# A change to a kernel

A Trainium2 kernel in Tile. Each change is traced through the code before it is run; then its result is given, and at the end why.

## The inputs

The reference program's inputs, by name, type and shape:

~~~text
x: float32 [8, 128, 36, 36]
L0_conv_c0: float32 [1, 128, 1, 1]
L0_conv_w_x: float32 [128, 128, 1, 1]
L0_conv_b_x: float32 [128]
L0_conv_w_qx: float32 [128, 128, 3, 3]
L0_conv_w_qc: float32 [128, 128, 3, 3]
L0_conv_w_kx: float32 [128, 128, 3, 3]
L0_conv_w_kc: float32 [128, 128, 3, 3]
L0_conv_w_vx: float32 [128, 128, 3, 3]
L0_conv_w_vc: float32 [128, 128, 3, 3]
L0_conv_w_z: float32 [128, 256, 1, 1]
L0_conv_b_z: float32 [128]
L0_conv_w_n: float32 [128, 256, 1, 1]
L0_conv_b_n: float32 [128]
L0_conv_w_h: float32 [128, 384, 1, 1]
L0_conv_b_h: float32 [128]
L0_conv_w_o: float32 [128, 128, 1, 1]
L0_conv_b_o: float32 [128]
L1_attn_mask: bool [4, 512]
L1_attn_Wq: float32 [128, 128]
L1_attn_bq: float32 [128]
L1_attn_Wk: float32 [128, 128]
L1_attn_bk: float32 [128]
L1_attn_w: float32 [128]
L1_attn_bw: float32 [1]
L1_ffn_gate_w: float32 [64, 128]
L1_ffn_gate_b: float32 [64]
L1_ffn_weight1: float32 [64, 129, 512]
L1_ffn_weight2: float32 [64, 513, 128]
~~~

## The kernel

This version passes the check below. Parts that the changes do not touch are left out, as marked.

~~~python
from collections import deque
from contextlib import ExitStack
import concourse.bass as bass
import concourse.tile as tile
from concourse import mybir
from concourse.masks import make_identity
from concourse._compat import with_exitstack
F32 = mybir.dt.float32
AF = mybir.ActivationFunctionType
ALU = mybir.AluOpType
AX = mybir.AxisListType
NB, C, H, W = 8, 128, 36, 36
N = H * W
HV, WV = H - 2, W - 2
HW = W // 2
D = HV * WV
CH = 432
NCH = N // CH
RC = H // NCH
T = 108
NT = N // T
TPC = CH // T
KT = [(j, min(128, N - j)) for j in range(0, N, 128)]
NKT = len(KT)
REM = KT[-1][1]
DT = 116
DTILES = [(o, min(DT, D - o)) for o in range(0, D, DT)]
NDT = len(DTILES)
KROWS = [(0, 12), (12, 11), (23, 11)]
G = 32
E, HID, O = 64, 512, 128
NHC = HID // 128
EG = 4
NGR = E // EG
NF = 8
FIVES = 4 * 5 * (NF // 2)
SLOTS = []
# ... lines 38 to 42 left out
NP = len(SLOTS)
IN_TURN = [m + i for m in range(NF // 2) for i in (0, NF // 2)]
LAG = 3
SHIFT = 6.5
DVE_PAIRS = (1, 4, 7, 10)
TURNS = (2, 5, 8, 11)
NEXT_AT = {k: IN_TURN[i : i + 2] for k, i in zip(TURNS, (1, 3, 5, 7))}
PACE = 400
HALVES = [slice(0, 64), slice(64, 128)]
REM_BANKS = [[(q + i, rows) for i in range(2) for rows in HALVES] for q in (0, 2)]
REM_BANKS.append([(NF // 2 + i, slice(0, 128)) for i in range(4)])
REM_SLOTS = [REM_BANKS[:2], REM_BANKS[2:]]
# ... lines 55 to 83 left out
):
# ... lines 85 to 87 left out
    const = ctx.enter_context(tc.tile_pool(name="const", bufs=1))
    small = ctx.enter_context(tc.tile_pool(name="small", bufs=3))
    dram = ctx.enter_context(
        tc.tile_pool(name="dram", bufs=1, space=bass.MemoryType.DRAM)
    )
    def loaded(ap, name, pool=const, tag=None):
        t = pool.tile(list(ap.shape), F32, tag=tag or name, name=name)
        nc.sync.dma_start(t, ap)
        return t
    kd = [dram.tile([NKT, 128, NF * 128], F32, tag=f"kd{b % 2}", name=f"kd{b}") for b in range(NB)]
    tokd = [dram.tile([N, C], F32, tag=f"tokd{b % 2}", name=f"tokd{b}") for b in range(NB)]
    t2d = [dram.tile([C, N], F32, tag=f"t2d{b}", name=f"t2d{b}") for b in range(NB)]
    gd = [dram.tile([E, N], F32, tag=f"gd{b}", name=f"gd{b}") for b in range(NB)]
    pooled_s = const.tile([128, E * NB + 32 - NB], F32, tag="pooled", name="pooled")
    nc.gpsimd.memset(pooled_s[:, E * NB :], 0.0)
    pooled = pooled_s[:, : E * NB].rearrange("p (e b) -> p e b", b=NB)
    ident = const.tile([128, 128], F32, tag="ident", name="ident")
    make_identity(nc, ident)
    with ExitStack() as loop, ExitStack() as score:
        def pool(name, bufs, stack=loop, side="left", space=bass.MemoryType.SB):
            return stack.enter_context(
                tc.tile_pool(name=name, bufs=bufs, side=side, space=space)
            )
# ... lines 111 to 123 left out
        def big_tile(name):
            return big.tile([128, NT * 128], F32, tag="big", name=name)
        def chunk_tile(name):
            return chunks.tile([128, CH], F32, tag="chunk", name=name)
        def aux(name):
            return ps_n.tile([128, 512], F32, tag="n", name=name)
        xs = {}
        def load_x(b):
            xs[b] = big_tile(f"x{b}")
            nc.sync.dma_start(xs[b][:, :N], x[b])
        raw_taps, turned_taps = {}, {}
        def load_raw_taps(w, name):
            h = big_tile(name)[:, : 12 * C].rearrange("p (y j c) -> p y j c", y=3, j=4)
            g = w.rearrange("i (y x) o -> i y x o", x=3)
            g1 = chunk_tile("g1")[:, : 3 * C].rearrange("p (y c) -> p y c", y=3)
            nc.sync.dma_start(h[:, :, 0, :], g[:, :, 0, :])
            nc.sync.dma_start(h[:, :, 3, :], g[:, :, 2, :])
            nc.sync.dma_start(g1, g[:, :, 1, :])
            raw_taps[name] = (h, g1)
# ... lines 143 to 157 left out
        bw_s = const.tile([128, 1], F32, tag="bw", name="bw_s")
# ... lines 159 to 161 left out
        eps = const.tile([128, 1], F32, tag="eps", name="eps")
        nc.gpsimd.memset(eps, 1e-5)
        ones = const.tile([128, 128], F32, tag="ones", name="ones")
        nc.gpsimd.memset(ones, 1.0)
        gavg = const.tile([C, C], F32, tag="gavg", name="gavg")
# ... lines 167 to 176 left out
        pairs = const.tile([128, 2, 2], F32, tag="pairs", name="pairs")
# ... lines 178 to 182 left out
        by_key = const.tile([128, 2, REM], F32, tag="by_key", name="by_key")
# ... lines 184 to 187 left out
        xpad = one.tile([C, H + 2, W + 2], F32, tag="xpad", name="xpad")
        nc.gpsimd.memset(xpad, 0.0)
        xwin = one.tile([C, 4, (H + 2) * HW], F32, tag="xwin", name="xwin")
        for r in (0, H + 1):
            nc.gpsimd.memset(xwin[:, :, r * HW : (r + 1) * HW], 0.0)
        hb = const.tile([C, 1], F32, tag="hb", name="hb")
        def context():
# ... lines 195 to 201 left out
            vc = small.tile([C, 1], F32, tag="vc", name="vc")
# ... lines 203 to 208 left out
        LNEXP = "natural_log_exp_and_others"
        nc.scalar.preload_act_table_set(LNEXP)
        def rsqrt(dst, var):
            nc.scalar.activation(dst, var, AF.Ln, bias=eps[: var.shape[0]])
            nc.scalar.activation(dst, dst, AF.Exp, scale=-0.5)
        TAKE = (False, 0)
        def step(rest=1):
            return (False, rest)
        def matmuls(rest=0):
            return (True, rest)
        behind = [0]
        def bmm(out, lhsT, rhs, **kw):
            behind[0] += max(out.free_size(), 128) + 20
            mm(out, lhsT, rhs, **kw)
        def turned_to(out, in_, identity):
            behind[0] += 148
            nc.tensor.transpose(out, in_, identity)
        def conv_turns(taps, rows, y0, dst, inner):
# ... lines 227 to 229 left out
            for j in range(4):
# ... lines 231 to 237 left out
                for (t0, cols), used in ((even, j < 3), (odd, j > 0)):
                    if used:
                        d = dst[:, :, cols]
                        m = ps[:, :, t0 : t0 + d.shape[-1]]
                        if j == 0 or (j == 1 and cols is odd[1]):
                            nc.vector.tensor_copy(d, m)
                        elif j == 2 and cols is odd[1]:
                            nc.vector.tensor_sub(d, d, m)
                        else:
                            nc.vector.tensor_add(d, m, d)
                yield matmuls()
        def turn_taps(name, eng):
            h, g1 = raw_taps[name]
            half = chunk_tile("half")[:, : 3 * C].rearrange("p (y c) -> p y c", y=3)
            eng.tensor_add(half, h[:, :, 0, :], h[:, :, 3, :])
            eng.tensor_scalar(half, half, 0.5, None, ALU.mult)
            eng.tensor_scalar(g1, g1, 0.5, None, ALU.mult)
            eng.tensor_add(h[:, :, 1, :], half, g1)
            eng.tensor_sub(h[:, :, 2, :], half, g1)
            turned_taps[name] = dram.tile([C, 12 * C], F32, tag=name, name=f"{name}_d")
            nc.sync.dma_start(turned_taps[name], h.rearrange("p y j c -> p (y j c)"))
        def load_taps(name):
            if name in raw_taps:
                return raw_taps.pop(name)[0]
            t = big_tile(name)[:, : 12 * C]
            nc.sync.dma_start(t, turned_taps[name])
            return t.rearrange("p (y j c) -> p y j c", y=3, j=4)
        taps = {}
        def normal(b):
# ... lines 267 to 272 left out
            st = small.tile([C, NCH, 6], F32, tag="gn_st", name="gn_st")
# ... lines 274 to 276 left out
            mv = small.tile([C, 2], F32, tag="gn_mv", name="gn_mv")
# ... lines 278 to 282 left out
            gm = small.tile([C, 1], F32, tag="gm", name="gm")
            nc.vector.tensor_copy(gm, pm[:, :1])
            dev = small.tile([C, 1], F32, tag="dev", name="dev")
# ... lines 286 to 293 left out
            rs = small.tile([C, 1], F32, tag="gn_rs", name="gn_rs")
# ... lines 295 to 304 left out
            bxn = small.tile([C, 1], F32, tag="bxn", name="bxn")
# ... lines 306 to 326 left out
        def grid(t, width):
            return t.rearrange("p (a b) -> p a b", b=width)
        def conv_keys(b):
            k = convolved["k"] = big_tile("k0")
            if b == 0:
                taps["k"] = load_taps("wk_t")
            for r0, nr in KROWS:
                yield from conv_turns(
                    taps["k"], (r0, nr), 1, grid(k[:, r0 * WV : (r0 + nr) * WV], WV), True
                )
        def tanh_parts(h):
            def exp():
                nc.scalar.activation(h, h, AF.Exp, scale=2.0)
            def log():
                nc.scalar.activation(h, h, AF.Ln, bias=ones[:, 0:1])
            def share():
                nc.scalar.activation(h, h, AF.Exp, scale=-1.0)
                nc.gpsimd.tensor_scalar(h, h, -2.0, 1.0, ALU.mult, ALU.add)
            return exp, log, share
        def layer0(b):
            r = xs[b][:, :N]
            k = convolved.pop("k")
            while gates:
                yield step()
# ... lines 351 to 378 left out
            for c in range(NCH):
                cols = slice(c * CH, (c + 1) * CH)
                q = chunk_tile("q0")
                for says in conv_turns(wq_t, (c * RC, RC), 0, grid(q, W), False):
                    yield says
                    if late and says == TAKE:
                        late.popleft()()
                yield matmuls(1)
# ... lines 387 to 389 left out
                def total(j):
                    n = DTILES[j][1]
                    of = ex[0] if j == 1 else tot
                    nc.gpsimd.tensor_add(tot[:n], of[:n], ex[j][:n])
# ... lines 394 to 441 left out
            if b == 0:
                return
            while late:
                yield step(1)
# ... lines 446 to 457 left out
        def signs():
            sign = big_tile("sign")[:, : NF * 128]
            nc.gpsimd.memset(sign, 0.0)
            for n, first, half in ((5, 0, sign[:, : NF * 64]), (6, FIVES, sign[:, NF * 64 :])):
                groups = NF * 64 >> n
                for r in range(n):
                    v = half.rearrange("p (g h b l) -> p g h b l", g=groups, b=2, l=2**r)
                    for bit, value in ((0, -1.0), (1, 1.0)):
# ... lines 466 to 470 left out
                        )
            return sign
        feat = {}
        def features(sign):
            for name, wt_s in zip(("a_q", "a_k"), w_in):
# ... lines 476 to 481 left out
                a = const.tile([C, NF * 128], F32, tag=name, name=name)
# ... lines 483 to 488 left out
            wb = small.tile([128, 2], F32, tag="wb", name="wb")
# ... lines 490 to 497 left out
            cs_s = const.tile([128, NF], F32, tag="cs", name="cs_s")
            fb_s = const.tile([128, NF], F32, tag="fb", name="fb_s")
# ... lines 500 to 502 left out
            absw = small.tile([128, 1], F32, tag="absw", name="absw")
# ... lines 504 to 509 left out
            eb_s = const.tile([128, 1], F32, tag="eb", name="eb_s")
# ... lines 511 to 513 left out
        def tokens(b):
            r = xs.pop(b)
            tok = big_tile("tok")[:, : NKT * C].rearrange("p (t c) -> p t c", c=C)
            st = small.tile([128, NKT, 6], F32, tag="ln_st", name="ln_st")
            mv = small.tile([128, NKT, 2], F32, tag="ln_mv", name="ln_mv")
# ... lines 519 to 550 left out
            rs = small.tile([128, NKT], F32, tag="ln_rs", name="ln_rs")
# ... lines 552 to 584 left out
            xr = two.tile([128, C + 1], F32, tag="xr", name="xr")
# ... lines 586 to 588 left out
        def first_tokens(c, hp):
            r = xs[0][:, :N]
            if c == 0:
                xh = big_tile("xh")[:, : NKT * (C + 1)].rearrange("p (t c) -> p t c", c=C + 1)
                nc.gpsimd.memset(xh[:, :, C : C + 1], 1.0)
                xr = two.tile([128, C + 1], F32, tag="xr", name="xr")
# ... lines 595 to 608 left out
            for some in ([(0, 1, 2)], [(3, 4, 5)], [(6, 7, 8), (9, 10)])[c]:
# ... lines 610 to 615 left out
                st = small.tile([128, 3, 6], F32, tag="ln_st", name="ln_st")
                mv = small.tile([128, 3, 2], F32, tag="ln_mv", name="ln_mv")
# ... lines 618 to 637 left out
                rs = small.tile([128, 3], F32, tag="ln_rs", name="ln_rs")[:, : len(some)]
# ... lines 639 to 655 left out
            if c == NCH - 1:
                xs.pop(0)
                for i in range(TPC):
                    nc.sync.dma_start(xr[32 * i : 32 * i + REM], xh[:REM, NKT - 1, :])
        def keys(b, tiles):
            xT = prepared[b][1]
            yield matmuls(1)
            for t in tiles:
                o, n = KT[t]
                first = (b, t) == (0, order[0])
                if first:
                    kf_of[0] = kfp.tile([128, NF, 128], F32, tag="kf", name="kf")
                for q0 in (0, NF // 2):
# ... lines 669 to 676 left out
                    else:
                        ks = kstp.tile([128, NF // 2, 128], F32, tag="ks", name="ks")
# ... lines 679 to 692 left out
        def query_block(b, c, q, qf):
            xT = prepared[b][1]
            pq = aux("pq1")
            bmm(pq[:, :CH], feat["a_q"][:, q * 128 : (q + 1) * 128], xT[:, c * CH : (c + 1) * CH],
               start=True, stop=True)
            yield TAKE
            nc.scalar.activation(qf[:, 0, :], pq[:, :CH], AF.Exp, bias=feat["fb_s"][:, q : q + 1])
            nc.gpsimd.tensor_scalar(
                qf[:, 1, :], qf[:, 0, :], feat["cs_s"][:, q : q + 1], None, ALU.mult
            )
            yield matmuls()
# ... lines 704 to 720 left out
        def weigh(pa, i, some, es, xh, xr):
            for j in some:
                if j < NKT - 1:
                    e, v = es[j][:, i * T : (i + 1) * T], xh[:, j, :]
                else:
                    rows = slice(32 * i, 32 * i + REM)
                    e, v = es[j][rows, :T], xr[rows]
                bmm(pa, e, v, start=(j == some[0]), stop=(j == some[-1]))
        def attend(b, c, es):
            xh, _, xr = prepared[b]
            if c == 0:
                t2 = big_tile("t2").rearrange("p (t c) -> p t c", c=128)
                mv = two.tile([T, NT, 2], F32, tag="t2_mv", name="t2_mv")
# ... lines 734 to 738 left out
            for i, at in enumerate(own):
                if i in early:
                    parts, sums = (order[NKT - 2 :],), early[i]
                else:
                    parts = (range(6), range(6, NKT))
                    sums = two.tile([T, C + 1], F32, tag="sums", name="sums")
# ... lines 745 to 752 left out
                inv = small.tile([T, 1], F32, tag="inv", name="inv")
# ... lines 754 to 757 left out
                st = small.tile([T, 6], F32, tag="t2_st", name="t2_st")
# ... lines 759 to 761 left out
            if c == NCH - 1:
                prepared.pop(b)
            if b == NB - 1:
                yield from gate_logits(b, [c])
        def gating(b):
            yield from gate_logits(b, range(NCH))
            yield from gate_tokens(b)
        logits = {}
        def gate_logits(b, chunks):
            t2, mv = attended[b]
            if b not in logits:
                logits[b] = (
                    big_tile("probs")[:E],
                    small.tile([E, NCH], F32, tag="mx", name="mx"),
# ... lines 776 to 779 left out
            rs = small.tile([T, len(tiles)], F32, tag="t2_rs", name="t2_rs")
            rsqrt(rs, mv[:, tiles[0] : tiles[-1] + 1, 1])
            yield matmuls()
            def turned(c, name):
                tp = aux("tp2")
                for j in range(TPC):
                    turned_to(tp[:, j * T : (j + 1) * T], t2[:T, c * TPC + j, :], ident[:T, :T])
                return tp, chunk_tile(name)
            at_end = b == NB - 1 and chunks[-1] == NCH - 1
            for c in chunks:
                tp, tt = turned(c, "t2T")
                yield TAKE
                if at_end:
                    for t in tiles:
                        nc.vector.tensor_scalar(
                            t2[:T, t, :], t2[:T, t, :], mv[:, t, 0:1],
                            rs[:, t - tiles[0] : t - tiles[0] + 1], ALU.subtract, ALU.mult,
                        )
                nc.vector.tensor_copy(tt, tp[:, :CH])
                nc.sync.dma_start(t2d[b][:, c * CH : (c + 1) * CH], tt)
                yield matmuls(1)
                for j0 in () if at_end else range(0, TPC, 2):
                    tp = aux("tp3")
                    for j in (j0, j0 + 1):
                        turned_to(tp[:T, j * C : (j + 1) * C], tt[:, j * T : (j + 1) * T], ident)
                    yield TAKE
                    behind[0] += 500
                    for j in (j0, j0 + 1):
                        t = c * TPC + j
                        nc.vector.tensor_scalar(
                            t2[:T, t, :], tp[:T, j * C : (j + 1) * C],
                            mv[:, t, 0:1], rs[:, t - tiles[0] : t - tiles[0] + 1],
                            ALU.subtract, ALU.mult,
                        )
                    yield matmuls()
            for c in chunks:
                tp, xc = turned(c, "xc")
                yield TAKE
                nc.vector.tensor_copy(xc, tp[:, :CH])
                yield matmuls(2)
                pg = aux("pg")
                bmm(pg[:E, :CH], gw_s, xc, start=True, stop=True)
                yield TAKE
                nc.vector.tensor_scalar(
                    pr[:, c * CH : (c + 1) * CH], pg[:E, :CH], gb_s, None, ALU.add, ALU.max,
                    accum_out=mx[:, c : c + 1],
                )
                if b == NB - 1:
                    nc.vector.max(
                        out=pr[:, N + 8 * c : N + 8 * c + 8], in_=pr[:, c * CH : (c + 1) * CH]
                    )
                yield matmuls()
        def keep_awake(n):
            ps = aux("idle")
            for i in range(n):
                mm(ps, ones, feat["a_k"][:, :512], start=True, stop=True)
        def gate_tokens(b):
            t2, _ = attended.pop(b)
            scores, mx = logits.pop(b)
            pr = scores[:, :N]
            nm = small.tile([E, 1], F32, tag="nm", name="nm")
            yield step()
            nc.vector.tensor_reduce(nm, mx, AX.X, ALU.max, negate=True)
            yield step(2)
            top = small.tile([E, 8], F32, tag="top", name="top")
            inv = small.tile([E, 1], F32, tag="ginv", name="ginv")
            if b == NB - 1:
                each = chunk_tile("each")[:E, :E]
            tot = small.tile([E, NCH], F32, tag="tot", name="tot")
            gt = big_tile("gt")[:E, :N]
            if b == NB - 1:
                keep_awake(6)
                nc.vector.max(out=top, in_=scores[:, N : N + 8 * NCH])
                nc.vector.match_replace(out=gt, in_to_replace=top, in_values=pr, imm_value=-1e30)
                all_of = big_tile("all")[:E, :N]
                nc.scalar.activation(all_of, pr, AF.Exp, bias=nm, accum_out=tot[:, 0:1])
                nc.vector.reciprocal(inv, tot[:, 0:1])
                nc.vector.tensor_scalar(each, ident[:E, :E], inv, None, ALU.mult)
                for g in range(2):
                    cols = slice(g * N // 2, (g + 1) * N // 2)
                    nc.scalar.activation(gt[:, cols], gt[:, cols], AF.Exp, bias=nm)
                    nc.vector.tensor_sub(gt[:, cols], all_of[:, cols], gt[:, cols])
                nc.scalar.activation(all_of, gt, AF.Copy, scale=inv)
            else:
                parts = [slice(c * CH, (c + 1) * CH) for c in range(NCH)]
                tops = gt[:, : NCH * 8].rearrange("p (c k) -> p c k", k=8)
                for c, cols in enumerate(parts):
                    nc.scalar.activation(
                        pr[:, cols], pr[:, cols], AF.Exp, bias=nm, accum_out=tot[:, c : c + 1]
                    )
                    yield step()
                yield step()
                nc.vector.tensor_reduce(inv, tot, AX.X, ALU.add)
                nc.vector.reciprocal(inv, inv)
                for cols in parts:
                    yield step()
                    nc.gpsimd.tensor_scalar(pr[:, cols], pr[:, cols], inv, None, ALU.mult)
                for c, cols in enumerate(parts):
                    yield step()
                    nc.vector.max(out=tops[:, c, :], in_=pr[:, cols])
                nc.vector.max(out=top, in_=gt[:, : NCH * 8])
                yield step()
                nc.vector.match_replace(out=gt, in_to_replace=top, in_values=pr, imm_value=0.0)
                for cols in parts:
                    yield step()
                    nc.gpsimd.tensor_sub(gt[:, cols], pr[:, cols], gt[:, cols])
            nc.sync.dma_start(gd[b], all_of if b == NB - 1 else gt)
            yield matmuls(3)
            half = NT // 2
            gT = []
            if b == NB - 1:
                ps = aux("each")
                mm(ps[:T, :E], ones[:E, :T], each, start=True, stop=True)
                shares = chunk_tile("shares")[:T, :E].rearrange("p (x e) -> p x e", x=1)
                nc.vector.tensor_copy(shares[:, 0, :], ps[:T, :E])
            for g in range(2):
                tp = aux("tpg")
                for j in range(half):
                    t = g * half + j
                    turned_to(
                        tp[:T, j * E : (j + 1) * E], gt[:, t * T : (t + 1) * T], ident[:E, :E]
                    )
                yield TAKE
                gT.append(chunk_tile("gT")[:T, : half * E].rearrange("p (t e) -> p t e", e=E))
                turned_gt = tp[:T, : half * E].rearrange("p (t e) -> p t e", e=E)
                if b == NB - 1:
                    nc.vector.tensor_mul(gT[g], turned_gt, shares.to_broadcast([T, half, E]))
                else:
                    nc.vector.tensor_copy(gT[g], turned_gt)
                yield matmuls(g)
            pp = aux("ppool")
            for t in range(NT):
                bmm(pp[:, :E], t2[:T, t, :], gT[t // half][:, t % half, :],
                    start=(t == 0), stop=(t == NT - 1))
            yield TAKE
            nc.vector.tensor_copy(pooled[:, :, b], pp[:, :E])
            yield matmuls()
        res = []
        w1s, w2s, ffn_bias = {}, {}, []
        def first_weights():
            t = one.tile(list(xwin.shape), F32, tag="xwin", name="w0").rearrange(
                "p j n -> p (j n)"
            )
            w1s[0] = t[:, : EG * HID].rearrange("p (e h) -> p e h", e=EG)
            nc.sync.dma_start(w1s[0], weight1[:EG, :128, :].rearrange("e d h -> d e h"))
            b1_s = t[:E, EG * HID : (EG + 1) * HID]
            nc.sync.dma_start(b1_s, weight1[:, 128, :])
            b2_s = t[:, (EG + 1) * HID : (EG + 1) * HID + O]
            for h in range(2):
                nc.sync.dma_start(b2_s[E * h : E * (h + 1)], weight2[:, HID, :])
            ffn_bias.extend((b1_s, b2_s))
        def residuals(n):
            for b in range(n):
                res.append(big_tile("res")[:, :N])
                nc.sync.dma_start(res[b], t2d[b])
                yield step()
        def drain(*gens):
            for g in gens:
                for _ in g:
                    pass
        order = list(range(NKT - 1))
        order.insert(5, NKT - 1)
        units = [(b, c, j) for b in range(NB) for c in range(NCH) for j in order]
        slots = []
        for u, (b, c, j) in enumerate(units):
            slots += [(u, k) for k in range(len(REM_SLOTS) if j == NKT - 1 else NP)]
        kf_of, qf_of, lq_of, live = {}, {}, {}, {}
        def banks(u, k):
            return 2 if units[u][2] < NKT - 1 else len(REM_SLOTS[k])
        group_of, ends = [], set()
        for p, (u, k) in enumerate(slots):
            rem = units[u][2] == NKT - 1
            alone = not rem and k % 3 == 0
            first = alone or (k == 0 if rem else k % 3 == 1)
            group_of.append((p, 0) if first else (group_of[-1][0], banks(u, k - 1)))
            if alone or not first:
                ends.add(p)
        def prefetch(u):
            if u < len(units) and u not in kf_of:
                b, c, j = units[u]
                assert (b, j) in made
                n = 128 if j < NKT - 1 else 32
                kf = kfp.tile([128, NF, 128], F32, tag="kf", name="kf")
                nc.sync.dma_start(
                    kf[:, :, :n], kd[b][j].rearrange("p (q t) -> p q t", t=128)[:, :, :n]
                )
                kf_of[u] = kf
        def new_block(b, c, q):
            qf = qfp.tile([128, 2, CH], F32, tag="qf", name="qf")
            qf_of[b, c, q] = qf
            return query_block(b, c, q, qf)
        def products(u, k, part, outs):
            b, c, j = units[u]
            kf = kf_of[u]
            if j < NKT - 1:
                q, rows = SLOTS[k]
                for h in range(2):
                    mm(outs[h][:, :CH], kf[rows[h], q, :], qf_of[b, c, q][rows[h], part, :],
                       start=True, stop=True)
                return
            for out, bank in zip(outs, REM_SLOTS[k]):
                for i, (q, rows) in enumerate(bank):
                    mm(out[32 * i : 32 * i + 32, :CH], kf[rows, q, :32],
                       qf_of[b, c, q][rows, part, :], start=True, stop=True)
        def denominators(p):
            if p >= len(slots):
                return
            u, k = slots[p]
            d = ps_d.tile([128, 2, 512], F32, tag="d", name="d")
            n = banks(u, k)
            products(u, k, 0, [d[:, h, :] for h in range(n)])
            g, o = group_of[p]
            if g == p:
                alone = p in ends
                lq_of[g] = lp.tile(
                    [128, 2 if alone else 4, CH], F32, tag="lq1" if alone else "lq", name="lq"
                )
            lq = lq_of[g]
            nc.scalar.activation(lq[:, o : o + n, :], d[:, :n, :CH], AF.Ln)
            if p in ends:
                some = lq[:, : o + n, :]
                nc.scalar.activation(some, some, AF.Exp, scale=-1.0)
        def numerators(p):
            ns = [ps_n.tile([128, 512], F32, tag="n", name="n") for _ in range(banks(*slots[p]))]
            products(*slots[p], 1, ns)
            return [ps[:, :CH] for ps in ns]
        def ending(u):
            return nc.vector if u == len(units) - 1 else nc.gpsimd
        def terms(p, ns):
            u, k = slots[p]
            g, o = group_of[p]
            lq = lq_of[g]
            mult = nc.vector.tensor_mul
            rem = units[u][2] == NKT - 1
            if k in DVE_PAIRS and not rem:
                if k == DVE_PAIRS[0]:
                    live["d"] = acc.tile([128, CH], F32, tag="accd", name="accd")
                    mult(live["d"], ns[0], lq[:, o, :])
                    mult(ns[1], ns[1], lq[:, o + 1, :])
                    nc.vector.tensor_add(live["d"], ns[1], live["d"])
                else:
                    for h in range(2):
                        mult(ns[h], ns[h], lq[:, o + h, :])
                    for h in range(2):
                        nc.vector.tensor_add(live["d"], ns[h], live["d"])
            else:
                rp = rpp.tile([128, 2, CH], F32, tag="rp", name="rp")
                for h, n in enumerate(ns):
                    mult(rp[:, h, :], n, lq[:, o + h, :])
                if rem:
                    live.setdefault("rem", []).extend(rp[:, h, :] for h in range(len(ns)))
                elif k == 0:
                    live["r"] = rp
                elif k == 2:
                    live["p"] = acc.tile([128, 2, CH], F32, tag="accp", name="accp")
                    nc.gpsimd.tensor_add(live["p"], live["r"], rp)
                else:
                    ending(u if k == NP - 1 else 0).tensor_add(live["p"], live["p"], rp)
            if p in ends:
                lq_of.pop(g)
        def sums(u):
            s = live.pop("p")
            ending(u).tensor_add(s[:, 0, :], s[:, 0, :], s[:, 1, :])
            d = live.pop("d")
            ending(u).tensor_add(d, s[:, 0, :], d)
            return d
        es = {}
        def exps(p, u, d):
            b, c, j = units[u]
            while urgent and (b, c) != (0, 0) and len(es.get((b, c), ())) == 1:
                urgent.run(p)
            e = etp.tile([128, CH], F32, tag="e", name="e")
            nc.scalar.activation(e[:, : d.shape[-1]], d, AF.Exp, bias=feat["eb_s"])
            es.setdefault((b, c), {})[j] = e
            if (b, c) == (NB - 1, NCH - 1) and len(es[b, c]) == NKT - 2:
                urgent.append(attend_early(b, c, es[b, c]))
            if len(es[b, c]) == NKT:
                urgent.append(attend(b, c, es.pop((b, c))))
        def rem_scores(p, u, rps):
            yield matmuls()
            ps = aux("rem")
            for h, rp in enumerate(rps):
                for i in range(TPC):
                    mm(ps[32 * i : 32 * i + 32, :T], by_key.rearrange("p x m -> p (x m)"),
                       rp[:, i * T : (i + 1) * T], start=(h == 0), stop=(h == len(rps) - 1))
            behind[0] += 3 * (T + 20)
            yield TAKE
            exps(p + 2, u, ps[:, :T])
            yield matmuls()
        class Lane(deque):
            wants_matmuls, ready = True, 0
            def run(self, p):
                says = next(self[0], None)
                if says is None:
                    self.popleft()
                self.wants_matmuls, rest = says or (True, 0)
                self.ready = p + rest
            def due(self, p, wants_matmuls):
                return self and self.wants_matmuls == wants_matmuls and self.ready <= p
        first_of_all, urgent, gates, background = lanes = [Lane() for _ in range(4)]
        balance = [0]
        def take_turns(p, k):
            for lane in lanes:
                if lane.due(p, False) and (k not in DVE_PAIRS or lane is first_of_all):
                    lane.run(p)
        def matmul_turn(p, turn, among):
            balance[0] = min(balance[0] + PACE, 3 * PACE)
            while turn:
                for lane in among:
                    paced = balance[0] < 0
                    if lane is not first_of_all and paced or lane is gates and urgent:
                        continue
                    if lane.due(p, True):
                        break
                else:
                    return
                before = behind[0]
                lane.run(p)
                while lane.due(p, False):
                    lane.run(p)
                balance[0] -= behind[0] - before
        drain(normal(0))
        for name in ("wv_t", "wq_t"):
            turn_taps(name, nc.gpsimd)
        sign = signs()
        drain(conv_keys(0))
        aside = deque([context(), features(sign)])
        def first_chunk_done(c, hp):
            if c == NCH - 1:
                urgent.append(first_tokens(c, hp))
                return
            aside.append(first_tokens(c, hp))
            if c == 1:
                aside.append(keys(0, order[:1]))
                aside.extend(new_block(0, 0, q) for q in IN_TURN[:4])
        rest = 0
        for i, _ in enumerate(layer0(0)):
            if rest > 0 or i <= 24 or not aside:
                rest -= 1
                continue
            says = next(aside[0], 0)
            if says == 0:
                aside.popleft()
            elif says is not None:
                rest = 2 * says[1]
        left = list(aside)
        for i in range(4):
            next(urgent[0])
            drain(*left[i : i + 1])
        drain(*left[4:])
        first_of_all.extend(new_block(0, 0, q) for q in IN_TURN[4:])
        for p in range(LAG):
            denominators(p)
        drain(keys(0, order[1:3]))
        prefetch(1)
        urgent.appendleft(keys(0, order[3:5]))
        urgent.append(keys(0, order[5:]))
        pending = deque()
        for p, (u, k) in enumerate(slots):
            b, c, j = units[u]
            rem = j == NKT - 1
            if k == 0:
                prefetch(u + 2)
                if c == 0 and j == 1:
                    if b > 0:
                        gates.append(gating(b - 1))
                    if b == NB - 1:
                        gates.append(residuals(4))
                        first_weights()
                    if b + 1 < NB:
                        background.extend(
                            (normal(b + 1), conv_keys(b + 1), layer0(b + 1), tokens(b + 1),
                             keys(b + 1, range(NKT)))
                        )
            take_turns(p, k)
            denominators(p + LAG)
            ns = numerators(p)
            terms(p, ns)
            if pending and pending[0][0] <= p:
                exps(p, *pending.popleft()[1:])
            last = p + 1 == len(slots) or slots[p + 1][0] != u
            if j == order[-1] and u + 1 < len(units):
                for q in NEXT_AT.get(k, ()):
                    first_of_all.append(new_block(*units[u + 1][:2], q))
            elif j == order[-2] and last and u + 2 < len(units):
                first_of_all.append(new_block(*units[u + 2][:2], IN_TURN[0]))
            behind_rem = k == 0 and u > 0 and units[u - 1][2] == NKT - 1
            matmul_turn(
                p, k == 1 if rem else k in TURNS or behind_rem,
                lanes[:1] if behind_rem else lanes,
            )
            if last and rem:
                first_of_all.append(rem_scores(p, u, live.pop("rem")))
            elif last:
                pending.append((p + 7, u, sums(u)))
        while pending:
            exps(p, *pending.popleft()[1:])
        take_turns(len(slots), 0)
        assert not first_of_all and not gates and not background
        score.close()
        wts = ctx.enter_context(
            tc.tile_pool(name="wts", bufs=10, side="right", reuse_waits="tile")
        )
        hidp = ctx.enter_context(tc.tile_pool(name="hidp", bufs=2, side="right"))
        ps_last = ctx.enter_context(
            tc.tile_pool(name="ps_last", bufs=4, side="right", space=bass.MemoryType.PSUM)
        )
        to_load = deque()
        for g in range(1, NGR + 2):
            if g < NGR:
                to_load.append((w1s, g))
            if g >= 2:
                to_load.append((w2s, g - 2))
        def load_next():
            of, g = to_load.popleft()
            es = slice(g * EG, (g + 1) * EG)
            of[g] = wts.tile([128, EG, HID], F32, tag="w", name="w")
            if of is w1s:
                nc.sync.dma_start(of[g], weight1[es, :128, :].rearrange("e d h -> d e h"))
            else:
                nc.sync.dma_start(
                    of[g], weight2[es, :HID, :].rearrange("e (p c) o -> p e (c o)", c=NHC)
                )
        keep_awake(4)
        urgent.run(len(slots))
        for _ in range(10):
            load_next()
        b1_s, b2_s = ffn_bias
        drain(*urgent)
        gates = [[etp.tile([128, CH], F32, tag="e", name="gates") for _ in range(NCH)]
                 for _ in range(NB // 2)]
        def load_gates(b):
            half = slice(E * (b % 2), E * (b % 2) + E)
            for c in range(NCH):
                nc.sync.dma_start(gates[b // 2][c][half], gd[b][:, c * CH : (c + 1) * CH])
        for b in range(NB - 1):
            load_gates(b)
        drain(gate_tokens(NB - 1))
    last = ctx.enter_context(tc.tile_pool(name="last", bufs=1))
    ends_p = ctx.enter_context(tc.tile_pool(name="ends", bufs=2))
    ps_more = ctx.enter_context(
        tc.tile_pool(name="ps_more", bufs=4, space=bass.MemoryType.PSUM)
    )
    def aux(name, of=ps_last):
        return of.tile([128, 512], F32, tag="aux", name=name)
    for b in range(len(res), NB):
        res.append(big_tile("res")[:, :N])
        nc.sync.dma_start(res[b], t2d[b])
    load_gates(NB - 1)
    by_image = last.tile([O, NB, E], F32, tag="by_image", name="by_image")
    hidden, hidden_t, outs = {}, {}, deque()
    def inner(g):
        ph = aux("phid")
        of_group = ident[:E, g * EG : (g + 1) * EG].rearrange("p (q x) -> p q x", x=1)
        which = hidp.tile([E, EG * 32], F32, tag="which", name="which")
        nc.gpsimd.tensor_copy(
            which.rearrange("p (q x) -> p q x", q=EG), of_group.to_broadcast([E, EG, 32])
        )
        mm(ph, which, b1_s, start=True, stop=False)
        for q in range(EG):
            o = (g * EG + q) * NB
            mm(ph[32 * q : 32 * q + 32, :], pooled_s[:, o : o + 32], w1s[g][:, q, :],
               start=False, stop=True)
        x = hidp.tile([128, HID], F32, tag="hid", name="hid")
        nc.scalar.activation(x, ph, AF.Gelu)
        hidden[g] = x
    def turned(g):
        x = hidden.pop(g)
        pt = aux("phT", ps_more)
        for c in range(NHC):
            nc.tensor.transpose(pt[:, c * 128 : (c + 1) * 128], x[:, c::NHC], ident)
        xt = hidp.tile([128, NHC, 128], F32, tag="hidT", name="hidT")
        nc.vector.tensor_copy(xt.rearrange("p c b -> p (c b)"), pt)
        hidden_t[g] = xt
    def outer(g):
        xt = hidden_t.pop(g)
        po = aux("pout")[:, :O]
        for c in range(NHC):
            for q in range(EG):
                mm(po[32 * q : 32 * q + 32, :], xt[:, c, 32 * q : 32 * q + 32],
                   w2s[g][:, q, c * O : (c + 1) * O],
                   start=(c == 0), stop=(c == NHC - 1))
        of_group = ends_p.tile([128, O], F32, tag="outs", name="outs")
        nc.vector.tensor_copy(of_group, po)
        outs.append((g, of_group))
    def sort_outs():
        g, of_group = outs.popleft()
        pt = aux("poT", ps_more)[:, :128]
        nc.tensor.transpose(pt, of_group, ident)
        nc.vector.tensor_copy(
            by_image[:, :, g * EG : (g + 1) * EG].rearrange("o b q -> o q b"),
            pt.rearrange("o (q x) -> o q x", q=EG)[:, :, :NB],
        )
    for g in range(NGR + 2):
        if g < NGR:
            inner(g)
        if 0 <= g - 2:
            outer(g - 2)
        if 0 <= g - 1 < NGR:
            turned(g - 1)
        if len(outs) > 1 or g == NGR + 1:
            sort_outs()
        for _ in range(min(1 + (g >= 2), len(to_load))):
            load_next()
    while outs:
        sort_outs()
    eos = []
    for h in range(NB // 2):
        pt = aux("peo", ps_more)[:, :O]
        nc.tensor.transpose(
            pt, by_image[:, 2 * h : 2 * h + 2, :].rearrange("o b e -> o (b e)"), ident
        )
        eos.append(last.tile([128, O], F32, tag=f"eo{h}", name="eo"))
        nc.vector.tensor_add(eos[h], pt, b2_s)
    for h in range(NB // 2):
        for c in range(NCH):
            cols = slice(c * CH, (c + 1) * CH)
            pfs = [aux("pf", of)[:, :CH] for of in (ps_last, ps_more)]
            for i in range(2):
                half = slice(E * i, E * i + E)
                mm(pfs[i], eos[h][half], gates[h][c][half], start=True, stop=True)
            for i in range(2):
                r = res[2 * h + i][:, cols]
                if i == 1 and c < NCH - 1:
                    held = ends_p.tile([128, CH], F32, tag="held", name="held")
                    nc.scalar.activation(held, pfs[i], AF.Copy)
                    nc.gpsimd.tensor_add(r, held, r)
                else:
                    nc.vector.tensor_add(r, pfs[i], r)
        for b in (2 * h, 2 * h + 1):
            nc.sync.dma_start(out[b], res[b])
def kernel(**inputs):
    import numpy as _np
    import concourse.bacc as _bacc
    import concourse.tile as _tile
    from concourse import mybir as _mybir
    from concourse.bass_utils import run_bass_kernel_spmd as _run
    a = {name: _np.asarray(v) for name, v in inputs.items()}
    def taps(w):
        return w.transpose(1, 2, 3, 0).reshape(C, 9, C)
    def column(v):
        return v.reshape(-1, 1)
    conv = {k[len("L0_conv_") :]: v for k, v in a.items() if k.startswith("L0_conv_")}
    att = {k[len("L1_attn_") :]: v for k, v in a.items() if k.startswith("L1_attn_")}
    weight1, weight2 = a["L1_ffn_weight1"], a["L1_ffn_weight2"]
    laid = {
        "x": a["x"].reshape(NB, C, N),
        "c0": conv["c0"].reshape(C, 1),
        "w_x": conv["w_x"].reshape(C, C).T,
        "b_x": column(conv["b_x"]),
        "w_q": taps(conv["w_qx"]),
        "w_k": taps(conv["w_kx"]),
        "w_v": taps(conv["w_vx"]),
        "w_vc": taps(conv["w_vc"]),
        "w_h": conv["w_h"].reshape(C, 3, C).transpose(2, 1, 0),
        "b_h": column(conv["b_h"]),
        "w_o": conv["w_o"].reshape(C, C).T,
        "b_o": column(conv["b_o"]),
        "wq1": att["Wq"].T,
        "bq1": column(att["bq"]),
        "wk1": att["Wk"].T,
        "bk1": column(att["bk"]),
        "w1v": column(att["w"]),
        "bw": att["bw"].reshape(1, 1),
        "gate_w": a["L1_ffn_gate_w"].T,
        "gate_b": column(a["L1_ffn_gate_b"]),
        "weight1": weight1,
        "bias1": weight1[:, 128, :].reshape(E, NHC, 128).transpose(2, 0, 1),
        "weight2": weight2,
        "bias2": weight2[:, HID, :].T,
    }
    nc = _bacc.Bacc("TRN2", target_bir_lowering=False, num_devices=1)
    arrays, args = {}, []
    for name, v in laid.items():
        v = _np.ascontiguousarray(v)
        arrays[f"in_{name}_dram"] = v
        args.append(
            nc.dram_tensor(
                f"in_{name}_dram", v.shape, _mybir.dt.from_np(v.dtype), kind="ExternalInput"
            ).ap()
        )
    args.append(nc.dram_tensor("out_0_dram", (NB, C, N), F32, kind="ExternalOutput").ap())
    with _tile.TileContext(nc) as tc:
        kernel_body(tc, *args)
    r = _run(nc, [arrays], core_ids=[0])
    return r.results[0]["out_0_dram"].reshape(NB, C, H, W)
~~~

## The check

Each version is built for the chip and then run in the instruction-level simulator with its race detector on. The run must end, and the outputs must be finite and agree with the reference within bounds. A version can fail by a data race, a semaphore race, a deadlock, NaN or inf, wrong values, a read of memory that it has not written, or a refusal by the build. The simulator fills memory that was never written with NaN and refuses most reads of bytes that still belong to an earlier tile. Tile gives a tile its slot at its first write; tiles of one tag take their slots in the order in which the code first writes them, while other ready work may be reordered; a deadlock over slots is found when the kernel is built. The race detector takes semaphore waits and drains, with what follows from them, as order. Queue order serves between TensorE's matmuls and transposes, except in the row-tile case below; on another engine it does not order a compute instruction's write after an earlier compute instruction's read, whatever the distance. It also counts as data races, when nothing orders them, two engines on one PSUM bank and 32-partition quadrant, reads included; two matmuls from different row tiles of one tiling mode into one bank and quadrant; and two Pool instructions in which different Q7 cores both read or both write the same 16 partitions, the cores being counted from each operand's start partition. A wait on an engine's compute instruction covers its earlier compute instructions. Most reads of SBUF or PSUM bytes last written under another tensor's name are refused, padding included.

## Change 1, to the kernel above

~~~diff
--- before.py
+++ after.py
@@ -981,13 +981,21 @@
                 for i, (q, rows) in enumerate(bank):
                     mm(out[32 * i : 32 * i + 32, :CH], kf[rows, q, :32],
                        qf_of[b, c, q][rows, part, :], start=True, stop=True)
-        def denominators(p):
-            if p >= len(slots):
+        begun = {}
+        def begin_denominators(p):
+            if p >= len(slots) or p in begun:
                 return
             u, k = slots[p]
             d = ps_d.tile([128, 2, 512], F32, tag="d", name="d")
             n = banks(u, k)
             products(u, k, 0, [d[:, h, :] for h in range(n)])
+            begun[p] = d
+        def denominators(p):
+            if p >= len(slots):
+                return
+            begin_denominators(p)
+            u, k = slots[p]
+            d, n = begun.pop(p), banks(u, k)
             g, o = group_of[p]
             if g == p:
                 alone = p in ends
@@ -1164,8 +1172,11 @@
             elif j == order[-2] and last and u + 2 < len(units):
                 first_of_all.append(new_block(*units[u + 2][:2], IN_TURN[0]))
             behind_rem = k == 0 and u > 0 and units[u - 1][2] == NKT - 1
+            turn = k == 1 if rem else k in TURNS or behind_rem
+            if turn and p >= NP:
+                begin_denominators(p + LAG + 1)
             matmul_turn(
-                p, k == 1 if rem else k in TURNS or behind_rem,
+                p, turn,
                 lanes[:1] if behind_rem else lanes,
             )
             if last and rem:
~~~

### Trace

1. The hunks in order.
 - Hunk 1 adds the dict `begun` and `begin_denominators(p)`. It takes a `ps_d` tile (tag "d", two banks) and issues the part 0 matmuls of slot p, which read `kf_of[u]` and `qf_of[b, c, q]`.
 - Hunk 1 also makes `denominators(p)` call it, pop the tile, then run Ln and Exp into `lq` as before.
 - Hunk 2 names `turn` and, when `turn and p >= NP`, calls `begin_denominators(p + LAG + 1)` before `matmul_turn`.

2. Bookkeeping of `begun`. At a turn in iteration p, slot p+4 is begun. In iteration p+1, `denominators(p + LAG)` is `denominators(p+4)`; the guard `p in begun` returns at once, and `begun.pop(p)` takes the tile. In an iteration without an earlier turn, `begin_denominators` creates it on the spot. Two turns in a row occur at rem k=1 and the following k=0 (`behind_rem`): the first begins s, the next iteration pops s and then begins s+1. At most one entry is alive, no slot is issued twice, and tiles are first written in slot order. At the end `p >= len(slots)` returns in both functions. This closes.

3. `n` and the shapes. `banks(u, k)` gives 2 for an ordinary slot and for rem k=0, and 1 for rem k=1, since `REM_SLOTS` splits three banks as two and one. Both functions compute it from the same (u, k), so Ln reads `d[:, :n, :CH]` as before. The operands of `mm` are unchanged.

4. How far ahead is a slot now read, and does its `kf` exist? `prefetch(u + 2)` runs at k=0 of unit u.
 - NP comes from left-out lines. The sign groups give it: the first half has 512>>5 = 16 groups of 32 rows, the second 512>>6 = 8 groups of 64, so 24 products, two a slot, make 12. `TURNS` ending at 11 agrees.
 - First permitted trip: p=14 (u=1, k=2) begins slot 18, unit 1; `prefetch(1)` came before the loop. At k=8, slot 24 is unit 2, fetched at k=0 of unit 0.
 - Tightest: the unit before rem (`order[4]`) at k=11. Then p+1 and p+2 are the two rem slots, p+3 is k=0 and p+4 is k=1 of unit u+2. That unit was prefetched at k=0 of u.
 - Rem k=1 begins slot k=3 of u+1; `behind_rem` k=0 begins k=4 of its own unit.
 No read goes past u+2, so `kf_of[u]` is always set and its DMA already issued.

5. The more dangerous read is `qf_of[b, c, q]`. `new_block` makes the tile at once, but `query_block` writes it only when its lane runs, inside `matmul_turn`, and the new call stands before `matmul_turn`. Could slot p+4 need a block which that very turn writes?
 - In the first unit it would: `first_of_all.extend(new_block(0, 0, q) for q in IN_TURN[4:])` is first run at p=2, and slot 6 would be begun at p=2 ahead of it. `p >= NP` keeps the call out of p=0..11, so slot 6 is issued at p=3 as before.
 - The order of `SLOTS` is left out. Still, slots 0..5 are issued through p=2's `denominators(5)`, before any turn at p=2, when only `IN_TURN[:4]` = 0, 4, 1, 5 exist. So slots 0..5 use only these.

6. The same question at a block change. `IN_TURN` is 0,4,1,5,2,6,3,7. Block 0 is appended at k=11 of the `order[-2]` unit, before that iteration's `matmul_turn`. `NEXT_AT` appends 4,1 at k=2, 5,2 at k=5, 6,3 at k=8 and 7 at k=11 of the last unit.
 - Does one turn complete them all? `query_block` is printed whole: it yields `TAKE` and `matmuls()`, both with rest 0. `matmul_turn` loops until no lane is due, and the pacing test exempts `first_of_all`. So each turn empties that lane, `rem_scores` included, whose yields also have rest 0.
 - Last unit k=5 begins slot 9 of the same unit, an old block.
 - k=8 begins slot 0 of the next block. Before that turn's lane work, 0,4,1,5,2 are written; slot 0 uses one of 0,4,1,5.
 - k=11 begins slot 3. Before it, 0,4,1,5,2,6,3 are written; only 7 is missing, and slot 3 cannot use it.
 - Next unit k=2 begins slot 6: all eight are written.
 - The rem unit is sixth in `order`, so its all-feature slots lie far from any block change.
 Every read follows its write in the code, and Tile puts the semaphore between them. This closes.

7. Can the earlier tile starve the "d" slots? The bufs of `ps_d` are in left-out lines. Within the printed users, d(p+4) is first written after Ln of p+3 has been issued, so any depth from one up finds a predecessor whose last reader is already in the code. Its own reader, Ln(p+4), comes in the next iteration, before d(p+5) is written. The work between, `aux` and `numerators`, takes `ps_n` tag "n". No printed line between asks for a "d" slot, so no cycle shows.

8. Does another pool see a changed order? `lq` is still made in `denominators`, in the same sequence with Ln, Exp and `terms`. A new `qf` in the turn waits for older readers; the moved matmuls now stand ahead of it, so a slot is freed no later in the code. Numerators keep their place. `kf` of a unit is still last read by its own numerators.

9. PSUM conflicts. The two outputs of an ordinary slot lie in separate banks of `d`, which suits their different row tiles. In a rem bank the four products go to separate 32-partition quadrants, and the check counts two matmuls from different row tiles as a race only in one bank and quadrant. The new neighbours on TensorE are matmuls into `aux` tiles, which are other live tiles and hence other banks. The reuse of a `d` slot against ScalarE's Ln is guarded by Tile's release wait. Each product has `start=True, stop=True`, so a stretched interval before Ln leaves no accumulation group open.

10. Values and pacing. `products` uses `mm`, not `bmm`, so `behind` and `balance` keep their values and lanes run at the same trips. `turn` has the same expression as the old argument and hides no other name in use. The arithmetic is identical; only the TensorE position of one slot's first matmuls moves.

11. Weighing. No fault was found. The riskiest new access is the read of `qf_of` at k=11 of a block's last unit and in the first unit. The first closes by `NEXT_AT` together with the emptied lane; the second by `if turn and p >= NP`. What stays unseen is the depth of `ps_d`, which step 7 does not depend on. The forecast is that the version passes.

Verdict before the run: it passes the check (chance of passing: 95 in 100).

### Result

The version passed the check. It also gave the right result on a Trainium2 chip.

## Why change 1 passed

A near version read memory that it had not written, or went out of bounds:

~~~text
RuntimeError: Attempt to read data for sbuf tensor qf_990 (id: 122) accessed memory that's uninitialized
~~~

From that version to this one:

~~~diff
--- before.py
+++ after.py
@@ -1174,5 +1174,5 @@
             behind_rem = k == 0 and u > 0 and units[u - 1][2] == NKT - 1
             turn = k == 1 if rem else k in TURNS or behind_rem
-            if turn:
+            if turn and p >= NP:
                 begin_denominators(p + LAG + 1)
             matmul_turn(
~~~

The riskiest access is the part 0 product's read of `qf_of[b, c, q]`. `new_block` enters the tile at once, but `query_block` writes it only when `matmul_turn` runs its lane, and `begin_denominators(p + LAG + 1)` stands ahead of that call.

In the first unit, slots 0 to 5 are issued before any turn. Blocks `IN_TURN[4:]` = 2, 6, 3, 7 are first written in the turn at p=2. Without the guard, slot 6 is begun in that same iteration, before those writes. The near version lacks only `and p >= NP`, and its message names a `qf` tile as uninitialized. That is likely slot 6 at p=2; the message gives neither slot nor block. With the guard, slot 6 is issued at p=3 by `denominators(p + LAG)`.

At later block changes `NEXT_AT`, with the append of `IN_TURN[0]` in the unit before, keeps the order. In the last unit, k=8 begins the next slot 0 with 0, 4, 1, 5, 2 written; k=11 begins slot 3 with 6 and 3 added; the next k=2 begins slot 6 with all eight written. The deciding rule comes from the code and the message: the writing instruction must be issued before the read, because a tile in the dict has no data yet.

The trace in hindsight. Step 5 decided it: it placed the hazard at p=2 and closed it with `if turn and p >= NP`; the near version's message fits that. Step 6 covered the later block changes, and its lists from `NEXT_AT` recount correctly. Step 6 says more than the page shows when it calls `query_block` printed whole: lines 704 to 720, right after its last printed `yield matmuls()`, are left out. Step 4's NP of 12 is inferred, since the lines filling `SLOTS` are left out, and step 5's claim that slot 6 needs a late block rested on the same lines; the near run makes it likely. Step 7 did without the unseen depth of `ps_d`, and the passing build settles that no slot deadlock arose. The chip run gave the right result too.

To carry over. When a matmul is issued one step earlier, ahead of the turn that runs queued generators, list for the first trips and for each block change which operand tiles have been written, not merely allocated, at the new place.
